# A change to a kernel

A Trainium2 kernel in raw Bass. Each change is traced through the code before it is run; then its result is given, and at the end why.

## The inputs

From the reference program:

~~~python
kernel_name = 'mk_conv_preact_d4_conv_nchw32_r4_dac04b'
~~~

The reference program's inputs, by name, type and shape:

~~~text
x: float32 [16, 32, 64, 64]
L0_conv_weight: float32 [32, 32, 3, 3]
L0_conv_bias: float32 [32]
L1_conv_weight_ih: float32 [96, 96]
L1_conv_bias_ih: float32 [96]
L1_conv_weight_hh: float32 [96, 32]
L1_conv_bias_hh: float32 [96]
L2_conv_w_real: float32 [32, 32, 16, 16]
L2_conv_w_imag: float32 [32, 32, 16, 16]
L3_conv_kernel_re: float32 [32, 32, 64, 33]
L3_conv_kernel_im: float32 [32, 32, 64, 33]
L3_conv_bias: float32 [32, 1, 1]
~~~

## The kernel

This version passes the check below. Parts that the changes do not touch are left out, as marked.

~~~python
import numpy as np
import concourse.bass as bass
from concourse import mybir
from contextlib import ExitStack
F32 = mybir.dt.float32
ALU = mybir.AluOpType
ACT = mybir.ActivationFunctionType
B, C, H, W = 16, 32, 64, 64
HM = 4
H4 = H // HM
P = HM * C
ROWS = H4 * W
KW = W // 2
NYQ = W // 2 + 1
PADK = NYQ + 1
MODES = 16
GB = 4
NG = B // GB
TILE = 2 * HM * B
XT = 2 * B
CHUNK_T = 16
CHUNK = CHUNK_T * XT
NCHUNK = 2 * H * 4 // CHUNK_T
PLANES = 3 * HM * B
EPS = 1e-5
WARM_X, WARM_CONV_NORM, WARM_SCAN_END, WARM_OPERAND, WARM_SQUARES, WARM_NORM = 6, 8, 8, 16, 8, 16
def constants():
# ... lines 28 to 32 left out
    group = np.kron(np.ones((HM, HM)), np.kron(np.eye(C // 2), np.ones((2, 2)))) / (2 * HM)
    fw = np.zeros((2, W, 2, 2, PADK))
    k = np.arange(NYQ)
    at = np.where(k < KW, 8 * (k // 8) + 2 * (k % 4) + (k // 4) % 2, KW)
    for b in range(2):
        fw[b][:, 0, b, at] = cos[:, :NYQ]
        fw[b][:, 1, b, at] = -sin[:, :NYQ]
    fh = np.stack([np.stack([cos, -sin], 1), np.stack([sin, cos], 1)])
    j = np.arange(H)
    row = 4 * (2 * (j // 8) + j % 2) + (j // 2) % 4
# ... lines 43 to 49 left out
    iw = np.concatenate([np.kron(np.eye(2), back_r), np.kron(np.eye(2), back_i)])
    parts = dict(ident=ident, fw=fw.reshape(P, -1), fh=fh.reshape(P, -1), ih=ih, iw=iw)
    return group.astype(np.float32), {k: v.astype(np.float32) for k, v in parts.items()}
KEPT_COLS = dict(ident=P, ih=P, iw=2 * W)
FORWARD_COLS = dict(fw=4 * PADK, fh=2 * H)
def program(nc, x, conv_w, conv_b, scan_wi, scan_wh, scan_b, w2, w3, w9, out_b, group_d, const_d, out):
    ctx = ExitStack()
    with ctx:
        def sem(name):
            return ctx.enter_context(nc.semaphore(name))
        def sb(name, cols):
            return ctx.enter_context(nc.sbuf_tensor(name, [P, cols], F32))
        image = sb("image", B * ROWS)
        spec = sb("spec", 2 * H * 4 * XT)
        work = sb("work", B * ROWS + 256)
        kept = sb("kept", sum(KEPT_COLS.values()))
# ... lines 66 to 72 left out
        psum = ctx.enter_context(nc.psum_tensor("psum", [P, 8, 512], F32))
        cm = {}
        for buf, widths in ((kept, KEPT_COLS), (forward_m, FORWARD_COLS)):
            at = 0
            for k, n in widths.items():
                cm[k] = buf[:, at:at + n]
                at += n
        at = [0]
        def sm(n):
            at[0] += n
            return small[:, at[0] - n:at[0]]
# ... lines 84 to 99 left out
        bias_s = sm(6)
        PADW = W + 2
        upper = [spec[:, i * H4 * PADW:(i + 1) * H4 * PADW] for i in range(2)]
        lower = [spec[:, (2 + i) * H4 * PADW:(3 + i) * H4 * PADW] for i in range(2)]
        HB = B * H4 // 2
        off = 4 * H4 * PADW
        def scan_buf():
            nonlocal off
            off += HB
            return spec[:, off - HB:off]
        state = [scan_buf() for _ in range(2)]
        upper_e = spec[:, off:off + 4 * HB]
        lower_e = spec[:, off + 4 * HB:off + 8 * HB]
        off += 8 * HB
        def edges_of(h, parity):
            at_ = (2 * parity + h) * HB
            return upper_e[:, at_:at_ + HB], lower_e[:, at_:at_ + HB]
        gr, gz, pre1, pre2, keep, mix = [[scan_buf() for _ in range(2)] for _ in range(6)]
        gn = [psum[:, 4 * h + 2, HB:2 * HB] for h in range(2)]
        bias_z = spec[:, off:off + 4 * C]
        columns = work[:, 0:B * ROWS]
        stage = work[:, 0:4096]
        by_w = work[:, 4096:8192]
        by_h = work[:, 8192:8192 + C * 4 * PADK]
        w2_m = work[:, 12544:16640]
        diag = [work[:, i * CHUNK_T * PLANES:(i + 1) * CHUNK_T * PLANES] for i in range(4)]
        w3_m = [w2_m[:, 1024 * i:1024 + 1024 * i] for i in range(4)]
        spec9 = conv_m[:, 0:16 * XT]
        squares = [diag[3][:, CHUNK * (i + 1):CHUNK * (i + 2)] for i in range(4)] \
            + [scan_m[:, CHUNK * (i % 2):CHUNK * (i % 2) + CHUNK] for i in range(4)]
        l2_copy = diag[3][:, 0:CHUNK]
        nyq = matrices[:, 0:2 * H * B]
        t_sum = psum[:, 6, :]
        t_pool = matrices[:, 2 * H * B:2 * H * B + H * B // 2]
        ystage = work[:, 0:4096]
        by_kh = work[:, 4096:8192]
        by_kw = work[:, 8192:12288]
        x_first = [sem(f"x_first{u}") for u in range(GB)]
        x_in = [None] + [sem(f"x_in{j}") for j in range(1, NG)]
        conv_w_in, scan_w_in, group_in, const_in = map(sem, ("conv_w_in", "scan_w_in", "group_in", "const_in"))
        conv_b_in, small_in = sem("conv_b_in"), sem("small_in")
        w2_in = sem("w2_in")
        w3_in = [sem(f"w3_in{i}") for i in range(4)]
        conv_zeroed, scan_zeroed, pads_zeroed, eps_set = map(sem, ("conv_zeroed", "scan_zeroed", "pads_zeroed", "eps_set"))
        table_in = sem("table_in")
        half0, half1 = sem("half0"), sem("half1")
        carried = sem("carried")
        stat0, stat1 = sem("stat0"), sem("stat1")
        sum0, sum1 = sem("sum0"), sem("sum1")
        dev0, dev1 = sem("dev0"), sem("dev1")
        norm_act, norm_pool = sem("norm_act"), sem("norm_pool")
        conv_done, conv_added = sem("conv_done"), sem("conv_added")
        columns_ready, last_columns = sem("columns_ready"), sem("last_columns")
        bias_spread, bias_turned, bias_written = map(sem, ("bias_spread", "bias_turned", "bias_written"))
        cur_first = [sem(f"cur_first{h}") for h in range(2)]
        cur_in = [sem(f"cur_in{parity}") for parity in range(2)]
        state_ready = [sem(f"state_ready{h}") for h in range(2)]
        sedge_ready = [sem(f"sedge_ready{h}") for h in range(2)]
        h_sum = [sem(f"h_sum{h}") for h in range(2)]
        lower_ready = [sem(f"lower_ready{h}") for h in range(2)]
        r_sum, z_sum, n_sum = [[sem(f"{g}_sum{h}") for h in range(2)] for g in "rzn"]
        r_gate, z_gate, n_gate = [[sem(f"{g}_gate{h}") for h in range(2)] for g in "rzn"]
        reset_done = [sem(f"reset_done{h}") for h in range(2)]
        pre_ready = [sem(f"pre_ready{h}") for h in range(2)]
        keep_ready = [sem(f"keep_ready{h}") for h in range(2)]
        mix_ready = [sem(f"mix_ready{h}") for h in range(2)]
        added = [sem(f"added{h}") for h in range(2)]
        staged = [sem(f"staged{q}") for q in range(2)]
        t_done, t_act, t_dve = sem("t_done"), sem("t_act"), sem("t_dve")
        w_done, w_act, w_dve = sem("w_done"), sem("w_act"), sem("w_dve")
        h_done, h_act, h_dve = sem("h_done"), sem("h_act"), sem("h_dve")
        half2 = sem("half2")
        stat2, sum2, dev2 = sem("stat2"), sem("sum2"), sem("dev2")
        stat3, sum3, dev3 = sem("stat3"), sem("sum3"), sem("dev3")
        diag_zeroed = sem("diag_zeroed")
        l2_pos, l2_pool, l2_neg = sem("l2_pos"), sem("l2_pool"), sem("l2_neg")
        l2_done, l2_moved = sem("l2_done"), sem("l2_moved")
        l2_added, l2_pool_added = sem("l2_added"), sem("l2_pool_added")
        sq_done, sq_summed = sem("sq_done"), sem("sq_summed")
        pos_ready, pos_pool, neg_ready = sem("pos_ready"), sem("pos_pool"), sem("neg_ready")
        mix_done, y_moved = sem("mix_done"), sem("y_moved")
        nyq_moved, sym, sym_pool = sem("nyq_moved"), sem("sym"), sem("sym_pool")
        ystaged = sem("ystaged")
        a_done, a_act, a_dve = sem("a_done"), sem("a_act"), sem("a_dve")
        b_done, b_act, b_dve = sem("b_done"), sem("b_act"), sem("b_dve")
        c_done, image_done = sem("c_done"), sem("image_done")
        stored = sem("stored")
        def steps_mean(n):
            return 1 + n + 2
        def steps_var(n):
            return steps_mean(n) + 3
        def steps_all(n):
            return steps_var(n) + 2
        KGN = steps_all(GB)
        EXTRA0 = steps_all(1) + steps_all(GB - 1) - KGN
        HALF_ADDED = 4 + 15 - 4
        L2_ADDED = 3 + 2 * HALF_ADDED
        STAT3 = 12
        ENERGY = 8.0 / (H * W) ** 2
        ds = bass.ds
        def images(j, n=GB):
            return image[:, ds(j * (GB * ROWS), n * ROWS)]
        def sc0_ready(j, u):
            return steps_all(1) if j is None and u == 0 else EXTRA0 + KGN * (1 if j is None else j + 1)
        def rows_of(buf, u):
            return buf[u % 2].rearrange("p (h w) -> p h w", w=PADW)[:, :, 1:1 + W]
        def source(j, u):
            return image[:, ds(j * (GB * ROWS) + u * ROWS, ROWS)].rearrange("p (h w) -> p h w", w=W)
        def to_cols(op, j, u, cols, *func, **kw_):
            dst = columns.rearrange("p (w b h) -> p w b h", b=B, h=H4)[:, cols, ds(j * GB + u, 1), :] \
                .rearrange("p w o h -> p (o h) w")
            src = image[:, ds(j * (GB * ROWS) + u * ROWS, ROWS)].rearrange("p (h w) -> p h w", w=W)[:, :, cols]
            return op(dst, src, *func, **kw_)
        def to_stage(copy, j, q, *func, rows_=slice(0, H4)):
            src = images(j)[:, q * 2 * ROWS:(q + 1) * 2 * ROWS].rearrange("p (b h w) -> p b h w", b=2, w=W)
            dst = stage[:, q * 2 * ROWS:(q + 1) * 2 * ROWS].rearrange("p (h b w) -> p b h w", b=2, w=W)
            return copy(dst[:, :, rows_], src[:, :, rows_], *func)
        def by_channel(copy, dst, n, *func):
            to = dst.rearrange("p (c m e) -> p m c e", m=P, e=2)[:, 16 * n:16 * n + 16]
            return copy(to, psum[:, n, :].rearrange("p (m c e) -> p m c e", m=16, e=2), *func)
        def to_by_h(copy, k, q, ri, *func):
            banks, chans = (2, 3) if k < 5 else (1, 2)
            at_ = (2 * k + 4) % 8
            src = psum[H * q:H * q + H, at_:at_ + banks, 0:4 * PADK * chans] \
                .rearrange("p n (c r m e) -> p n c r m e", c=chans, r=2, e=2)[:, :, :, ri]
            dst = by_h[H * ri:H * ri + H, :].rearrange("p (q m c e) -> p q m c e", q=2, c=C, e=2) \
                [:, q, :, 6 * k:6 * k + banks * chans].rearrange("p m (n c) e -> p n c m e", n=banks)
            return copy(dst, src, *func)
        def to_spectrum(copy, j, n, *func):
            if n < 8:
                g, t = n // 4, n % 4
                src = psum[:, n, :].rearrange("p (b r k) -> p b r k", b=GB, r=2)
                dst = spec[:, :].rearrange("p (g k t r b) -> p g t b r k", g=2, k=H, t=4, r=2)
                dst = dst[:, g, t, ds(j * GB, GB)]
            else:
                src = psum[:, 0, 0:2 * 16 * GB].rearrange("p (b r k) -> p b r k", b=GB, r=2)
                dst = spec9.rearrange("p (k r b) -> p b r k", k=16, r=2)[:, ds(j * GB, GB)]
            return copy(dst, src, *func)
        rstd_bank = psum[:, 5, 256:256 + B]
        def positive(multiply, slot, m, columns_, dev):
            src = columns_[C * m:C * m + C, :].rearrange("p (t r b) -> p t r b", r=2, b=B)
            dst = diag[slot][C * m:C * m + C, :].rearrange("p (t k q b) -> p t k q b", k=3, q=4, b=B)[:, :, 1:3, m, :]
            scale = dev[C * m:C * m + C, :].unsqueeze(1).unsqueeze(1).broadcast_to([C, CHUNK_T, 2, B])
            return multiply(dst, src, scale, ALU.mult)
        def negated(multiply, slot, m, columns_, dev):
            src = columns_[C * m:C * m + C, :].rearrange("p (t r b) -> p t r b", r=2, b=B)[:, :, 1]
            dst = diag[slot][C * m:C * m + C, :].rearrange("p (t k q b) -> p t k q b", k=3, q=4, b=B)[:, :, 0, m, :]
            scale = dev[C * m:C * m + C, :].unsqueeze(1).broadcast_to([C, CHUNK_T, B])
            return multiply(dst, src, scale, ALU.mult)
        def negative(activation, slot, m):
            d = diag[slot][C * m:C * m + C, :].rearrange("p (t k q b) -> p t k q b", k=3, q=HM, b=B)
            return activation(d[:, :, 0, m, :], d[:, :, 2, m, :], ACT.Copy, scale=-1.0)
        def chunk(c):
            return spec[:, ds(c * CHUNK, CHUNK)]
        def low_result(t, m, half):
            return psum[C * t:C * t + C, 2 * half:2 * half + 2, :] \
                .rearrange("p n (k r q b) -> p (n k) r q b", k=4, r=2, q=4)[:, :, :, m, :]
        def low_copy(m, half):
            return l2_copy[C * m:C * m + C, half * CHUNK // 2:(half + 1) * CHUNK // 2] \
                .rearrange("p (k r b) -> p k r b", r=2, b=B)
        def add_low(add, t, m, half):
            res = low_copy(m, half) if t == 3 else low_result(t, m, half)
            low = spec[C * m:C * m + C, 2 * half * CHUNK:2 * (half + 1) * CHUNK] \
                .rearrange("p (k t r b) -> p k t r b", t=4, r=2, b=B)[:, :, t]
            return add(low, low, res, ALU.add)
        ON_POOL = [(3, m) for m in range(HM)]
        def symmetrise_step(add, ri, half_b, t_buf, k):
            part = slice(half_b * (B // 2), (half_b + 1) * (B // 2))
            y0 = spec[0:C, 0:H * 4 * XT].rearrange("p (k r q b) -> p k r q b", r=2, q=4, b=B)[:, :, ri, 0, part]
            n32 = nyq[0:C, :].rearrange("p (r k b) -> p r k b", r=2, b=B)[:, 1 - ri, :, part]
            ts = t_buf[0:C, :].rearrange("p (k b) -> p k b", b=B // 2)
            back_ = slice(H - 1, 0, -1)
            mirror = ALU.add if ri == 0 else ALU.subtract
            if k == 0:
                return add(ts[:, 1:H], y0[:, 1:H], y0[:, back_], mirror)
            if k == 1:
                return add(ts[:, 0:1], y0[:, 0:1], y0[:, 0:1], mirror)
            if k == 2:
                return add(ts, ts, n32, ALU.subtract if ri == 0 else ALU.add)
            if k == 3:
                return add(y0[:, 1:H], ts[:, 1:H], n32[:, back_], ALU.add)
            return add(y0[:, 0:1], ts[:, 0:1], n32[:, 0:1], ALU.add)
        BY_ACT, BY_DVE = (0, 1, 3, 4, 6, 7), (2, 5)
        T_ORDER = (4, 6, 0, 2, 5, 7, 1, 3)
        def to_kw(copy, k, x_, ri, *func):
            src = psum[H * x_:H * x_ + H, 2 * k:2 * k + 2, :].rearrange("p n (o r h e) -> p (n o) r h e", o=4, r=2, e=2)[:, :, ri]
            dst = by_kw[H * ri:H * ri + H, :].rearrange("p (x h o e) -> p x o h e", x=2, o=C, e=2)[:, x_, 8 * k:8 * k + 8]
            return copy(dst, src, *func)
        block = ctx.enter_context(nc.Block())
        @block.sync
        def _(sp):
            for u in range(GB):
                sp.dma_start(image[:, u * ROWS:(u + 1) * ROWS], x[:, u * ROWS:(u + 1) * ROWS]).then_inc(x_first[u], 16)
            sp.wait_ge(conv_w_in, 16 * 6)
            for j in range(1, NG):
                sp.dma_start(images(j), x[:, j * GB * ROWS:(j + 1) * GB * ROWS]).then_inc(x_in[j], 16)
            sp.wait_ge(scan_zeroed, 1)
            sv = scan_m[:, :].rearrange("p (k m) -> p k m", m=P)
            for hi in range(HM):
                lo, up = max(0, hi - 1), min(HM, hi + 2)
                sp.dma_start(sv[C * hi:C * hi + C, 0:3, C * lo:C * up],
                             scan_wi[:, :, C * (lo - hi + 1):C * (up - hi + 1)]).then_inc(scan_w_in, 16)
                sp.dma_start(sv[C * hi:C * hi + C, 3:5, C * hi:C * hi + C], scan_wh[:, 0:2]).then_inc(scan_w_in, 16)
                sp.dma_start(sv[C * hi:C * hi + C, 6, C * hi:C * hi + C], scan_wh[:, 2]).then_inc(scan_w_in, 16)
# ... lines 304 to 307 left out
            SIDES = ((upper_e, slice(0, P // 2)), (lower_e, slice(P // 2, P)))
            def first_current(h):
                for e, q in SIDES:
                    sp.dma_start(e[q, 2 * HB + h * HB:2 * HB + (h + 1) * HB],
                                 columns[q, 2 * HB + h * HB:2 * HB + (h + 1) * HB]).then_inc(cur_first[h], 16)
            def current(w, parity):
                for e, q in SIDES:
                    sp.dma_start(e[q, parity * 2 * HB:(parity + 1) * 2 * HB],
                                 columns[q, ds(w * (2 * HB), 2 * HB)]).then_inc(cur_in[parity], 16)
            sp.wait_ge(pads_zeroed, 12)
            sp.wait_ge(columns_ready, B // 2)
# ... lines 319 to 339 left out
            with sp.Fori(1, NCHUNK // 4) as q:
                for i in range(4):
                    sp.wait_ge(mix_done, q * 4 + (i - 2))
                    slot = (i + 1) % 4
                    sp.dma_start(w3_m[slot], w3[:, ds(q * 4096 + i * 1024, 1024)]).then_inc(w3_in[slot], 16)
            with sp.Fori(0, NG - 1) as j:
                sp.wait_ge(image_done, j * 16 + 16)
                sp.dma_start(out[:, ds(j * (GB * ROWS), GB * ROWS)], images(j)).then_inc(stored, 16)
            last = (NG - 1) * GB * ROWS
            for i in range(4):
# ... lines 350 to 354 left out
        def _(pool):
            pool.dma_start(group_m[:, :], group_d).then_inc(group_in, 16)
            for hm in range(HM):
                q = slice(C * hm, C * hm + C)
                pool.dma_start(bias_c[q, :], conv_b).then_inc(conv_b_in, 16)
            for hm in range(HM):
                q = slice(C * hm, C * hm + C)
                pool.dma_start(bias_o[q, :], out_b).then_inc(small_in, 16)
                pool.dma_start(bias_s[q, :], scan_b).then_inc(small_in, 16)
            nc.gpsimd.memset(scan_m[:, :], 0.0).then_inc(scan_zeroed, 1)
            def normalise_parts(j, u, first=False):
# ... lines 366 to 368 left out
                up, lo, x_ = rows_of(upper, u), rows_of(lower, u), source(j, u)
                parts = ((slice(P - C, P), up[P - C:P, 1:H4], x_[P - C:P, 0:H4 - 1]),
                         (slice(C, 2 * C), lo[C:2 * C], x_[C:2 * C]),
                         (slice(0, C), lo[0:C, 0:H4 - 1], x_[0:C, 1:H4]))
                for i, (q, to, of) in enumerate(parts):
                    before = 3 * (j * GB + u) + i
                    if before:
                        pool.wait_ge(norm_pool, before)
                    nc.gpsimd.tensor_scalar(to, of, sc0[j % 2][q, u:u + 1], sh0[j % 2][q, u:u + 1],
                                            ALU.mult, ALU.add).then_inc(norm_pool, 1)
            pool.wait_ge(scan_zeroed, 1)
# ... lines 380 to 385 left out
            def lower_edge(h, parity):
                return edges_of(h, parity)[1].rearrange("p (b h) -> p b h", h=H4)[0:C, :, 0:H4 - 1]
            def below(buf):
                return buf.rearrange("p (b h) -> p b h", h=H4)[0:C, :, 1:H4]
            def add_state(h, w):
                col = image[:, h * (B // 2 * ROWS):(h + 1) * (B // 2 * ROWS)] \
                    .rearrange("p (n w) -> p n w", w=W)[:, :, ds(w, 1)]
                nc.gpsimd.tensor_tensor(col, col, state[h].unsqueeze(2), ALU.add).then_inc(added[h], 1)
            def scan_step(h, w, parity):
                pool.wait_ge(keep_ready[h], w)
                pool.wait_ge(mix_ready[h], w)
                nc.gpsimd.tensor_tensor(lower_edge(h, parity), below(mix[h]), below(keep[h]),
                                        ALU.subtract).then_inc(lower_ready[h], 1)
                pool.wait_ge(state_ready[h], w + 1)
                add_state(h, w)
# ... lines 401 to 467 left out
            with pool.Fori(2, NG) as j:
                pool.wait_ge(a_done, j * 8)
                nc.gpsimd.tensor_copy(ystage.rearrange("p (n b) -> p n b", b=GB),
                                      spec[:, :].rearrange("p (n b) -> p n b", b=B)[:, :, ds(j * GB, GB)]
                                      ).then_inc(ystaged, 1)
        @block.tensor
        def _(pe):
            mm = nc.tensor.matmul
            cv = conv_m[:, :].rearrange("p (k m) -> p k m", m=P)
            sv = scan_m[:, :].rearrange("p (k m) -> p k m", m=P)
            def keep_warm(n, data):
                for _ in range(n):
                    mm(psum[:, 4, 0:P], data, data, start=True, stop=True)
            def sum0_of(lo, n, need):
                pe.wait_ge(stat0, need)
                mm(psum[:, 7, 2 * lo:2 * (lo + n)], group_m[:, :], mv0[:, 2 * lo:2 * (lo + n)],
                   start=True, stop=True).then_inc(sum0, 1)
            def sum1_of(lo, n, need):
                pe.wait_ge(stat1, need)
                mm(psum[:, 6, 2 * lo:2 * (lo + n)], group_m[:, :], mv1[:, 2 * lo:2 * (lo + n)],
                   start=True, stop=True).then_inc(sum1, 1)
            def conv_group(j, first, last):
                for u in range(GB):
# ... lines 491 to 495 left out
                    for half in range(2):
# ... lines 497 to 499 left out
                        for kx in range(3):
                            for i, rows_ in enumerate(both):
                                o = slice(i * (P // 2), (i + 1) * (P // 2))
                                last_mm = mm(psum[o, n % 4, :], cv[:, kx, o], rows_[:, 8 * half:8 * half + 8, kx:kx + W],
                                             start=kx == 0, stop=kx == 2)
                        last_mm.then_inc(conv_done, 1)
# ... lines 506 to 518 left out
            pe.wait_ge(bias_spread, 4)
            for g in range(4):
                for row in (C, 2 * C):
                    last = mm(psum[row:row + C, 5, P * g:P * g + P], bias_z[:, C * g:C * g + C], cm["ident"],
                              start=True, stop=True)
            last.then_inc(bias_turned, 1)
            conv_group(NG - 1, False, True)
            sum1_of(0, GB - 1, (NG - 1) * KGN + steps_mean(GB - 1))
            keep_warm(WARM_CONV_NORM, group_m)
            sum1_of(GB - 1, 1, (NG - 1) * KGN + steps_all(GB - 1) + steps_mean(1))
            keep_warm(WARM_CONV_NORM, group_m)
            HALVES = [slice(i * (P // 2), (i + 1) * (P // 2)) for i in range(2)]
            def from_state(h, w, g):
                if g == 0:
                    pe.wait_ge(state_ready[h], w)
                for o in HALVES:
                    mm(psum[o, 4 * h + g, 0:HB], sv[:, g, o], state[h], start=True, stop=False)
            def from_edges(h, g, parity, starts=False):
                for o, e in zip(HALVES, edges_of(h, parity)):
                    last = mm(psum[o, 4 * h + g, 0:HB], sv[:, 3 + g, o], e, start=starts, stop=True)
                return last
            def half_step(h, w, parity, nth):
                from_state(h, w, 0)
                from_state(h, w, 2)
                if nth is None:
                    pe.wait_ge(cur_first[h], 32)
                else:
                    pe.wait_ge(cur_in[parity], nth * 32)
                pe.wait_ge(sedge_ready[h], w)
                pe.wait_ge(lower_ready[h], w)
                from_edges(h, 0, parity).then_inc(r_sum[h], 1)
                from_edges(h, 3, parity, True).then_inc(h_sum[h], 1)
                from_edges(h, 2, parity).then_inc(n_sum[h], 1)
                from_state(h, w, 1)
                from_edges(h, 1, parity).then_inc(z_sum[h], 1)
            pe.wait_ge(scan_w_in, 16 * 14)
            pe.wait_ge(bias_written, 2)
            pe.wait_ge(conv_added, 2 * B)
            half_step(0, 1, 1, None)
            pe.wait_ge(stat1, (NG - 1) * KGN + steps_all(GB - 1) + steps_all(1))
            half_step(1, 1, 1, None)
            with pe.Fori(0, (W - 4) // 4) as i:
                for k in range(4):
                    for h in range(2):
                        half_step(h, i * 4 + (k + 2), k % 2, i * 2 + (k // 2 + 1))
            for w in (W - 2, W - 1):
                for h in range(2):
                    half_step(h, w, w % 2, w // 2)
            bw = by_w.rearrange("p (c m e) -> p m c e", m=P, e=2)
            bh = by_h.rearrange("p (b k c e) -> p b e k c", b=GB, c=C, e=2)
            sg = stage.rearrange("p (q h b w) -> p q h b w", q=2, b=2, w=W)
            pe.wait_ge(const_in, 32)
            pe.wait_ge(r_gate[1], W - 1)
            keep_warm(WARM_SCAN_END, cm["ident"])
            for h in range(2):
                pe.wait_ge(z_gate[h], W - 1)
                pe.wait_ge(pre_ready[h], W - 1)
            def transposes(j, first=False):
                for n in range(8):
                    if first and n % 2 == 0 and n < 4:
                        pe.wait_ge(staged[0], 1 + n // 2)
                    elif n % 4 == 0:
                        pe.wait_ge(staged[n // 4], j + (2 if n == 0 else 1))
                    if not first and n % 2 == 0:
                        pe.wait_ge(w_act, j * 12 + (n - 6))
                        pe.wait_ge(w_dve, j * 12 + (n - 6))
                    for i in range(4):
                        h4 = 4 * (n % 4) + i
                        last = nc.tensor.transpose(psum[:, n, P * i:P * i + P], sg[:, n // 4, h4, :, :], cm["ident"])
                    last.then_inc(t_done, 1)
            def over_w(j, first):
                pe.wait_ge(t_act, j * 6 + 6)
                pe.wait_ge(t_dve, j * 2 + 2)
                for k in range(6):
                    if not first and k < 3:
                        pe.wait_ge(h_act, j * 6 + (k - 2))
                        if k < 2:
                            pe.wait_ge(h_dve, j * 3 + (k - 1))
                    if k >= 4:
                        pe.wait_ge(w_act, j * 12 + 2 * (k - 3))
                        pe.wait_ge(w_dve, j * 12 + 2 * (k - 3))
                    for c in range(6 * k, min(6 * k + 6, C)):
                        last = mm(psum[:, (c // 3 + 4) % 8, 4 * PADK * (c % 3):4 * PADK * (c % 3) + 4 * PADK],
                                  bw[:, :, c // 2, c % 2], cm["fw"],
                                  start=True, stop=True)
                    last.then_inc(w_done, 1)
            def over_h(j, last_group=False):
                pe.wait_ge(w_act, j * 12 + 12)
                pe.wait_ge(w_dve, j * 12 + 12)
                for n in range(8):
                    if not last_group:
                        if n in BY_DVE:
                            pe.wait_ge(t_dve, j * 2 + (3 + BY_DVE.index(n)))
                        else:
                            pe.wait_ge(t_act, j * 6 + (7 + BY_ACT.index(n)))
                    for b in range(GB):
                        last = mm(psum[:, n, 2 * H * b:2 * H * b + 2 * H], bh[:, b, n % 2, 4 * (n // 2):4 * (n // 2) + 4], cm["fh"],
                                  start=True, stop=True)
                    last.then_inc(h_done, 1)
                if last_group:
                    pe.wait_ge(h_act, j * 6 + 2)
                    pe.wait_ge(stat2, B + 2)
                    mm(psum[:, 1, 0:2 * B], group_m, mv, start=True, stop=True).then_inc(sum2, 1)
                pe.wait_ge(h_act, j * 6 + 1)
                fh = cm["fh"].rearrange("p (r k) -> p r k", r=2)
                for b in range(GB):
                    for q in range(4):
                        last = mm(psum[C * q:C * q + C, 0, 32 * b:32 * b + 32], bh[:, b, 0, KW // 2],
                                  fh[:, :, 16 * q:16 * q + 16], start=True, stop=True)
                last.then_inc(h_done, 1)
            transposes(0, True)
            over_w(0, True)
            transposes(1)
            over_h(0)
            with pe.Fori(1, NG - 1) as j:
                over_w(j, False)
                transposes(j + 1)
                over_h(j)
            over_w(NG - 1, False)
            over_h(NG - 1, True)
            def tiles(weights, planes, bank, done, starts=True):
                wt = weights.rearrange("p (t r o) -> p t r o", r=2, o=C)
                pl = planes.rearrange("p (t m) -> p t m", m=PLANES)
                for k in range(CHUNK_T // 4):
                    for r, from_, to in ((0, 64, 192), (1, 0, 128)):
                        for q in range(4):
                            o = psum[C * q:C * q + C, bank, TILE * k:TILE * k + TILE]
                            t = 4 * k + q
                            last = mm(o, wt[:, t, r, :], pl[:, t, from_:to], start=starts and k == 0 and r == 0,
                                      stop=r == 1, skip_group_check=True)
                last.then_inc(done, 1)
            def sum_squares(s_):
                pe.wait_ge(sq_done, s_ + 2 + s_ // 4)
                mm(psum[:, 6 + s_ // 4, :], group_m, squares[s_], start=s_ % 4 == 0, stop=s_ % 4 == 3
                   ).then_inc(sq_summed, 1)
            pe.wait_ge(h_act, 6 * NG - 1)
            keep_warm(WARM_OPERAND, cm["ident"])
            pe.wait_ge(w2_in, 16)
            for c in range(4):
                pe.wait_ge(l2_pos, 3 * (c + 1))
                pe.wait_ge(l2_pool, 2 * (c + 1))
                pe.wait_ge(l2_neg, 3 * (c + 1))
                tiles(w2_m[:, 1024 * c:1024 * c + 1024], diag[c % 2], c, l2_done)
            for s_ in range(4):
                sum_squares(s_)
            pe.wait_ge(stat3, 1)
            mm(psum[:, 5, 0:B], group_m, delta, start=True, stop=True).then_inc(sum3, 1)
            for s_ in range(4, 8):
                if s_ == 6:
                    keep_warm(WARM_SQUARES, cm["ident"])
                sum_squares(s_)
            keep_warm(WARM_NORM, cm["ident"])
            def mix(s_, slot, bank, weights_in, y_needed, starts=True):
                pe.wait_ge(w3_in[slot], weights_in)
                pe.wait_ge(pos_ready, s_ * 3 + 3)
                pe.wait_ge(pos_pool, s_ * 2 + 2)
                pe.wait_ge(neg_ready, s_ * 3 + 3)
                if y_needed is not None:
                    pe.wait_ge(y_moved, y_needed)
                tiles(w3_m[slot], diag[slot], bank, mix_done, starts)
# ... lines 679 to 688 left out
            def back_transposes(j, first):
                if first:
                    src = spec[:, :].rearrange("p (g k r q b) -> p g k r q b", g=2, k=H, r=2, q=4)
                    pe.wait_ge(nyq_moved, 8)
                    pe.wait_ge(sym, 10)
                    pe.wait_ge(sym_pool, 10)
                else:
                    src = ys
                    pe.wait_ge(ystaged, j + 1)
                for i_, n in enumerate(T_ORDER if first else range(8)):
# ... lines 699 to 704 left out
                    for i in range(4):
                        last = nc.tensor.transpose(psum[:, n, P * i:P * i + P], src[:, g, :, :, i, b], cm["ident"])
                    last.then_inc(a_done, 1)
            def back(j, first, last_group=False):
                pe.wait_ge(a_act, j * 6 + 6)
                pe.wait_ge(a_dve, j * 2 + 2)
                for n in range(8):
                    if not first:
                        pe.wait_ge(image_done, j * 16 + (2 * n - 14))
                    for i in range(4):
                        last = mm(psum[:, n, P * i:P * i + P], kh[:, :, 2 * n + i // 2, i % 2], cm["ih"],
                                  start=True, stop=True)
                    last.then_inc(b_done, 1)
# ... lines 718 to 721 left out
                for n in range(8):
# ... lines 723 to 727 left out
                    for i in range(2):
                        for x_ in range(2):
                            at_ = 256 * i + 128 * x_
                            last = mm(psum[:, n, at_:at_ + 128], kwv[:, x_, n, i], cm["iw"], start=True, stop=True)
                    last.then_inc(c_done, 1)
            back_transposes(0, True)
# ... lines 734 to 738 left out
        def _(act):
            a = nc.scalar.activation
            def deviation(d, v_, lo, n, stat_sem, need, dev_sem):
                act.wait_ge(stat_sem, need)
                a(d[:, lo:lo + n], v_[:, lo:lo + n], ACT.Sqrt, bias=eps_c).then_inc(dev_sem, 1)
            def normalise(j, u, first=False):
                act.wait_ge(stat0, sc0_ready(None if first else j, u))
                if not (first and u < 2):
                    act.wait_ge(conv_done, j * 8 + 2 * (u - 1))
                up, lo, x_ = rows_of(upper, u), rows_of(lower, u), source(j, u)
                for to, of, q in ((up, x_, slice(0, P - C)), (lo, x_, slice(2 * C, P))):
                    a(to[q], of[q], ACT.Identity, scale=sc0[j % 2][q, u:u + 1], bias=sh0[j % 2][q, u:u + 1]).then_inc(norm_act, 1)
            def to_columns(j, images_):
                for u in images_:
                    to_cols(a, j, u, slice(0, W), ACT.Identity, scale=sc1[:, u:u + 1],
                            bias=sh1[:, u:u + 1]).then_inc(columns_ready, 1)
            def conv_group(j, first, last):
# ... lines 756 to 773 left out
            for hi in range(HM):
                lo, up = max(0, hi - 1), min(HM, hi + 2)
                act.dma_start(cv[C * hi:C * hi + C, 0:3, C * lo:C * up],
                              conv_w[:, :, C * (lo - hi + 1):C * (up - hi + 1)]).then_inc(conv_w_in, 16)
# ... lines 778 to 789 left out
            turned = psum[:, 5, 0:4 * P].rearrange("p (k m) -> p k m", m=P)
            for row, o in ((C, slice(P // 2, P)), (2 * C, slice(0, P // 2))):
                a(sv[row:row + C, 3:7, o], turned[row:row + C, :, o], ACT.Copy).then_inc(bias_written, 1)
            conv_group(NG - 1, False, True)
# ... lines 794 to 800 left out
            act.wait_ge(stat1, before + steps_all(1))
            to_cols(a, NG - 1, GB - 1, slice(0, W // 2), ACT.Identity, scale=sc1[:, GB - 1:GB],
                    bias=sh1[:, GB - 1:GB]).then_inc(columns_ready, 1)
            def state_edges(h, w, parity):
                act.wait_ge(state_ready[h], w + 1)
                s = state[h].rearrange("p (b h) -> p b h", h=H4)
                up = edges_of(h, parity)[0].rearrange("p (b h) -> p b h", h=H4)
                a(up[P - C:P, :, 1:H4], s[P - C:P, :, 0:H4 - 1], ACT.Copy).then_inc(sedge_ready[h], 1)
            def reset_gate(h, w):
                act.wait_ge(r_sum[h], w)
                a(gr[h], psum[:, 4 * h, 0:HB], ACT.Sigmoid).then_inc(r_gate[h], 1)
            def update_gate(h, w):
                act.wait_ge(z_sum[h], w)
                a(gz[h], psum[:, 4 * h + 1, 0:HB], ACT.Sigmoid).then_inc(z_gate[h], 1)
            def candidate(h, w):
                act.wait_ge(pre_ready[h], w)
                a(gn[h], pre2[h], ACT.Tanh).then_inc(n_gate[h], 1)
            def scan_step(w, parity):
                reset_gate(0, w)
                state_edges(1, w - 1, parity)
                update_gate(0, w)
                candidate(0, w)
                reset_gate(1, w)
                state_edges(0, w, 1 - parity)
                update_gate(1, w)
                candidate(1, w)
# ... lines 827 to 834 left out
            for i in range(2):
                to_stage(a, 0, 0, ACT.Copy, rows_=slice(8 * i, 8 * i + 8)).then_inc(staged[0], 1)
            act.wait_ge(added[1], W)
            def move_by_w(j):
                for i, n in enumerate(BY_ACT):
                    act.wait_ge(t_done, j * 8 + (n + 1))
                    by_channel(a, by_w, n, ACT.Copy).then_inc(t_act, 1)
            def forward(j, last_group=False):
                for k in range(6):
# ... lines 844 to 862 left out
            def square(s_):
                if s_ >= 6:
                    act.wait_ge(sq_summed, s_ - 1)
                buf = squares[s_]
                a(buf, chunk(s_ % 4), ACT.Square).then_inc(sq_done, 1)
                if s_ % 4 == 0:
                    act.wait_ge(sq_done, s_ + 1 + s_ // 4)
                    a(buf[0:C, 0:B], buf[0:C, 0:B], ACT.Copy, scale=0.5).then_inc(sq_done, 1)
# ... lines 871 to 890 left out
            def negatives(s_, slot):
                for m in range(3):
                    act.wait_ge(pos_ready, s_ * 3 + (m + 1))
                    negative(a, slot, m).then_inc(neg_ready, 1)
            def move_y(c, i, need):
                act.wait_ge(mix_done, need)
                a(chunk(c), psum[:, i, :], ACT.Copy).then_inc(y_moved, 1)
            def move_nyquist(t):
                src = psum[C * t:C * t + C, 4, :].rearrange("p (k r q b) -> p r q k b", k=4, r=2, q=4)
                dst = nyq[0:C, :].rearrange("p (r q k t b) -> p r q k t b", r=2, q=4, k=4, b=B)
                for ri in range(2):
                    a(dst[:, ri, :, :, t], src[:, ri], ACT.Copy).then_inc(nyq_moved, 1)
            def full(q, with_nyquist=False):
                for i in range(4):
                    if with_nyquist:
                        move_nyquist(i)
                    negatives(q * 4 + (i + 1), (i + 1) % 4)
                    if i == 0:
                        move_y(q * 4 - 1, 3, q * 4 + 1)
                    else:
                        move_y(q * 4 + (i - 1), i - 1, q * 4 + (i + 1))
# ... lines 912 to 923 left out
            def move_transposes(j, order):
                for i, n in enumerate(order):
                    if i in BY_ACT:
                        act.wait_ge(a_done, j * 8 + (i + 1))
                        by_channel(a, by_kh, n, ACT.Copy).then_inc(a_act, 1)
            def move_kh(j):
                for k in range(4):
                    act.wait_ge(b_done, j * 8 + (2 * k + 2))
                    for ri in range(2):
                        to_kw(a, k, 0, ri, ACT.Copy).then_inc(b_act, 1)
            yv = ystage.rearrange("p (n b) -> p n b", b=GB)
            sv_ = spec[:, :].rearrange("p (n b) -> p n b", b=B)
            move_transposes(0, T_ORDER)
            a(yv[:, 0:512], sv_[:, 0:512, GB:2 * GB], ACT.Copy).then_inc(ystaged, 1)
# ... lines 938 to 942 left out
        def _(dve):
            v = nc.vector
            def chain(norm, lo, n, base):
                half_sem, stat_sem, sum_sem, dev_sem, bnv, mv_, gs_, sq_, var_, dev_in, bank, scale, shifted = norm
                cols = slice(lo, lo + n)
                m = mv_.rearrange("p (u k) -> p u k", k=2)[:, cols]
                g = gs_.rearrange("p (u k) -> p u k", k=2)[:, cols]
                q = sq_[:, cols]
                count = [0]
                def step(ins):
                    count[0] += 1
                    ins.then_inc(stat_sem, 1)
                def settle():
                    dve.wait_ge(stat_sem, base + count[0])
                def to_mean(halves):
                    dve.wait_ge(half_sem, halves)
                    step(v.memset(q, 0.0))
                    for u in range(lo, lo + n):
                        step(v.bn_aggr(mv_[:, 2 * u:2 * u + 2], bnv[:, 12 * u:12 * u + 12]))
                    settle()
                    step(v.tensor_tensor(q, m[:, :, 0], m[:, :, 0], ALU.mult))
                    settle()
                    step(v.tensor_tensor(m[:, :, 1], m[:, :, 1], q, ALU.add))
                    assert count[0] == steps_mean(n)
                def to_var(sums):
                    dve.wait_ge(sum_sem, sums)
                    step(v.tensor_copy(gs_[:, 2 * lo:2 * (lo + n)], psum[:, bank, 2 * lo:2 * (lo + n)]))
                    settle()
                    step(v.tensor_tensor(q, g[:, :, 0], g[:, :, 0], ALU.mult))
                    settle()
                    step(v.tensor_tensor(var_[:, cols], g[:, :, 1], q, ALU.subtract))
                    assert count[0] == steps_var(n)
                def to_scale(devs):
                    dve.wait_ge(dev_sem, devs)
                    step(v.reciprocal(scale[:, cols], dev_in[:, cols]))
                    settle()
                    step(v.scalar_tensor_tensor(out=shifted[:, cols], in0=g[:, :, 0], scalar=-1.0, in1=scale[:, cols],
                                                op0=ALU.mult, op1=ALU.mult))
                    settle()
                    assert count[0] == steps_all(n)
# ... lines 983 to 985 left out
            def half_stats(bnv, half_sem, j, u, halves=(0, 1)):
                for k in [2 * u + half for half in halves]:
                    at_ = 6 * (k % 8)
                    v.bn_stats(bnv[:, at_:at_ + 6],
                               image[:, ds(j * (GB * ROWS) + 512 * k, 512)]).then_inc(half_sem, 1)
            def add_conv(j, u, halves=(0, 1)):
                for half in halves:
                    dve.wait_ge(conv_done, j * 8 + (2 * u + half + 1))
                    part = image[:, ds(j * (GB * ROWS) + (2 * u + half) * 512, 512)]
                    v.scalar_tensor_tensor(out=part, in0=psum[:, (2 * u + half) % 4, :], scalar=bias_c[:, 0:1],
                                           in1=part, op0=ALU.add, op1=ALU.add).then_inc(conv_added, 1)
# ... lines 997 to 1074 left out
            one[2](NG + 1)
            to_cols(v.tensor_scalar, NG - 1, GB - 1, slice(W // 2, W), sc1[:, GB - 1:GB], sh1[:, GB - 1:GB],
                    ALU.mult, ALU.add).then_inc(last_columns, 1)
            for h in range(2):
# ... lines 1079 to 1081 left out
            def new_state(h, w):
# ... lines 1083 to 1089 left out
                dve.wait_ge(lower_ready[h], w)
                v.scalar_tensor_tensor(out=keep[h], in0=gz[h], scalar=1.0, in1=columns[:, ds(w * (2 * HB) + h * HB, HB)],
                                       op0=ALU.subtract, op1=ALU.mult).then_inc(keep_ready[h], 1)
                dve.wait_ge(n_gate[h], w)
# ... lines 1094 to 1107 left out
            def step2(ins):
                n2[0] += 1
                ins.then_inc(stat2, 1)
            def settle2():
                dve.wait_ge(stat2, n2[0])
            m16 = mv.rearrange("p (b k) -> p b k", k=2)
            g16 = gs.rearrange("p (b k) -> p b k", k=2)
            def mean_of_all():
                dve.wait_ge(half2, 32)
                for b in range(B):
                    step2(v.bn_aggr(mv[:, 2 * b:2 * b + 2], bn[:, 12 * b:12 * b + 12]))
                settle2()
                step2(v.tensor_tensor(sq, m16[:, :, 0], m16[:, :, 0], ALU.mult))
                settle2()
                step2(v.tensor_tensor(m16[:, :, 1], m16[:, :, 1], sq, ALU.add))
                assert n2[0] == B + 2
            def variance_of_all():
                dve.wait_ge(sum2, 1)
                step2(v.tensor_copy(gs, psum[:, 1, 0:2 * B]))
                settle2()
                step2(v.tensor_tensor(sq, g16[:, :, 0], g16[:, :, 0], ALU.mult))
                settle2()
                step2(v.tensor_tensor(var, g16[:, :, 1], sq, ALU.subtract))
                assert n2[0] == B + 5
            def move_by_w(j):
                for n in BY_DVE:
                    dve.wait_ge(t_done, j * 8 + (n + 1))
                    by_channel(v.tensor_copy, by_w, n).then_inc(t_dve, 1)
            def forward(j, last_group=False):
                for k in range(6):
# ... lines 1138 to 1142 left out
                for k in range(8):
                    v.bn_stats(bn[:, ds(j * 48 + 6 * k, 6)],
                               image[:, ds(j * (GB * ROWS) + 512 * k, 512)]).then_inc(half2, 1)
                    if not last_group and k in (3, 5, 7):
                        dve.wait_ge(h_done, j * 9 + (k + 1))
# ... lines 1148 to 1164 left out
            settle2()
            dc = spec[0:C, 0:B]
            step2(v.tensor_tensor(dc, dc, shift[0:C, :], ALU.subtract))
            step2(v.tensor_scalar(neg_rstd, rstd, -1.0, None, ALU.mult))
# ... lines 1169 to 1177 left out
            res = psum[:, 0:4, :].rearrange("p n (k r q b) -> p (n k) r q b", k=4, r=2, q=4)
            col0 = spec[0:C, 0:H * 4 * XT].rearrange("p (k t r b) -> p k t r b", t=4, r=2, b=B)[:, :, 0]
            o = res[0:C, :, :, 0, :]
            for half_ in range(2):
# ... lines 1182 to 1190 left out
                lo, hi = (1, 8) if half_ == 0 else (8, MODES)
                for sign, ri, dst in ((0.5, 0, col0[:, lo:hi, 0, :]), (0.5, 1, col0[:, lo:hi, 1, :]),
                                      (0.5, 0, col0[:, H - lo:H - hi:-1, 0, :]),
                                      (-0.5, 1, col0[:, H - lo:H - hi:-1, 1, :])):
                    v.scalar_tensor_tensor(out=dst, in0=o[:, lo:hi, ri, :], scalar=sign, in1=dst,
                                           op0=ALU.mult, op1=ALU.add).then_inc(l2_added, 1)
                for t in range(3):
# ... lines 1198 to 1201 left out
            def step3(ins):
                n3[0] += 1
                ins.then_inc(stat3, 1)
            def settle3():
                dve.wait_ge(stat3, n3[0])
# ... lines 1207 to 1231 left out
            def positives(s_, slot, columns_, need):
                if need is not None:
                    dve.wait_ge(mix_done, need)
                for m in range(3):
                    positive(v.tensor_tensor, slot, m, columns_, rstd_bank).then_inc(pos_ready, 1)
            def full(q):
                for i in range(4):
                    positives(None, (i + 1) % 4, chunk(q * 4 + i), q * 4 + (i - 2))
            def symmetrise(ri, half_b, before):
                for k in range(5):
                    if k >= 2:
                        dve.wait_ge(sym, before + min(k, 3))
                    symmetrise_step(v.tensor_tensor, ri, half_b, t_sum, k).then_inc(sym, 1)
                dve.wait_ge(sym, before + 5)
# ... lines 1246 to 1257 left out
            def move_transposes(j, order):
                for i, n in enumerate(order):
                    if i in BY_DVE:
                        dve.wait_ge(a_done, j * 8 + (i + 1))
                        by_channel(v.tensor_copy, by_kh, n).then_inc(a_dve, 1)
            def move_kh(j):
                for k in range(4):
                    dve.wait_ge(b_done, j * 8 + (2 * k + 2))
                    for ri in range(2):
                        to_kw(v.tensor_copy, k, 1, ri).then_inc(b_dve, 1)
            def add_result(j):
                for n in range(8):
                    dve.wait_ge(c_done, j * 8 + (n + 1))
                    for i in range(2):
                        part = images(j).rearrange("p (b h w) -> p h b w", b=GB, w=W)[:, 2 * n + i]
                        res = psum[:, n, 256 * i:256 * i + 256].rearrange("p (b w) -> p b w", b=GB)
                        v.scalar_tensor_tensor(out=part, in0=res, scalar=bias_o[:, 0:1], in1=part,
                                               op0=ALU.add, op1=ALU.add).then_inc(image_done, 1)
            yv = ystage.rearrange("p (n b) -> p n b", b=GB)
            sv_ = spec[:, :].rearrange("p (n b) -> p n b", b=B)
            move_transposes(0, T_ORDER)
            dve.wait_ge(y_moved, NCHUNK)
# ... lines 1280 to 1286 left out
def kernel(x, L0_conv_weight, L0_conv_bias, L1_conv_weight_ih, L1_conv_bias_ih, L1_conv_weight_hh,
# ... lines 1288 to 1290 left out
    def rows(a, n=P):
        return np.ascontiguousarray(a).reshape(n, -1)
# ... lines 1293 to 1309 left out
    args = [nc.dram_tensor(f"{n}_dram", a.shape, F32, kind="ExternalInput").ap() for n, a in arrays.items()]
    args.append(nc.dram_tensor("out_dram", [P, B * ROWS], F32, kind="ExternalOutput").ap())
# ... lines 1312 to 1316 left out
~~~

## The check

Each version is built for the chip and then run in the instruction-level simulator with its race detector on. The run must end, and the outputs must be finite and agree with the reference within bounds. A version can fail by a data race, a semaphore race, a deadlock, NaN or inf, wrong values, a read of memory that it has not written, or a refusal by the build. The simulator fills memory that was never written with NaN and refuses most reads of bytes that still belong to an earlier tile.

## Change 1, to the kernel above

~~~diff
--- before.py
+++ after.py
@@ -586,6 +586,7 @@
                         h4 = 4 * (n % 4) + i
                         last = nc.tensor.transpose(psum[:, n, P * i:P * i + P], sg[:, n // 4, h4, :, :], cm["ident"])
                     last.then_inc(t_done, 1)
+            fw = cm["fw"].rearrange("p (r b k) -> p b r k", r=2, b=2)
             def over_w(j, first):
                 pe.wait_ge(t_act, j * 6 + 6)
                 pe.wait_ge(t_dve, j * 2 + 2)
@@ -598,9 +599,11 @@
                         pe.wait_ge(w_act, j * 12 + 2 * (k - 3))
                         pe.wait_ge(w_dve, j * 12 + 2 * (k - 3))
                     for c in range(6 * k, min(6 * k + 6, C)):
-                        last = mm(psum[:, (c // 3 + 4) % 8, 4 * PADK * (c % 3):4 * PADK * (c % 3) + 4 * PADK],
-                                  bw[:, :, c // 2, c % 2], cm["fw"],
-                                  start=True, stop=True)
+                        to = psum[:, (c // 3 + 4) % 8, 4 * PADK * (c % 3):4 * PADK * (c % 3) + 4 * PADK] \
+                            .rearrange("p (r b k) -> p b r k", r=2, b=2)
+                        for b in range(2):
+                            rows_ = slice(W * b, W * b + W)
+                            last = mm(to[:, b], bw[rows_, :, c // 2, c % 2], fw[rows_, b], start=True, stop=True)
                     last.then_inc(w_done, 1)
             def over_h(j, last_group=False):
                 pe.wait_ge(w_act, j * 12 + 12)
~~~

### Trace

1. The diff, hunk by hunk.
- Hunk 1 adds a TensorE-side view `fw` of `cm["fw"]` as `p b r k`, with r=2, b=2, k=PADK=34. It adds no instruction.
- Hunk 2, in `over_w`, replaces one K=128 matmul per channel with two K=64 matmuls. They read `bw[rows_, ...]` and `fw[rows_, b]` on partitions 0-63 (b=0) and 64-127 (b=1), and write `to[:, b]` in bank `(c // 3 + 4) % 8`. `w_done` is incremented on the last one. No waits change.

2. Are the values the same? `constants` builds `fw = np.zeros((2, W, 2, 2, PADK))` and fills only `fw[b][:, 0, b, at]` and `fw[b][:, 1, b, at]`. After `reshape(P, -1)`, partition = 64·b + w and column = 68·r + 34·b' + k, nonzero only for b' = b. The old output column (r, b', k) summed over 128 rows, of which only rows 64·b' to 64·b'+63 met nonzero entries. The new matmul for b contracts exactly those rows. The arithmetic agrees.

3. Shapes and coverage. `bw[rows_, :, c // 2, c % 2]` is [64, 128], so M=128. `fw[rows_, b]` is [64, 2, 34], N=68. `to[:, b]` is [128, 2, 34]. For c=0: bank 4, b=0 writes columns 0-33 and 68-101, b=1 writes 34-67 and 102-135. For c=14: bank (4+4)%8=0, base 272, up to column 407. For c=31: bank (10+4)%8=6, base 136, up to 271. Together the pair fills the same 136 columns as before, within 512, so `to_by_h` reads only written columns.

4. Operand legality. Both operands start at partition 0 or both at 64, and the output starts at partition 0. The Trainium skill, "TensorE: Matmul & The Clock Gate", says the tile position's row follows the start partition of the SBUF operands and allows 0/32/64/96. The tiles are therefore (0, 0) and (64, 0), both legal positions. All operands are fp32 in SBUF or PSUM, and later dims step within the row.

5. Who writes the bytes read? `by_w` is written by `by_channel` and guarded by `pe.wait_ge(t_act, j * 6 + 6)` and `pe.wait_ge(t_dve, j * 2 + 2)`: 6 and 2 at j=0, 24 and 8 at j=3. `cm["fw"]` sits behind `pe.wait_ge(const_in, 32)`; its loading DMA is among the lines left out. The new reads are subsets of the old reads under the same waits.

6. Written-bits. Every matmul has `start=True, stop=True`. The b=1 matmul clears the bits of the bank but leaves data, then overwrites its own columns. Nothing accumulates in this bank, so the b=0 results stay readable.

7. Semaphore counts. `last.then_inc(w_done, 1)` still fires once per k, six per group. `last` is the b=1 matmul of the final channel (c=5 for k=0, c=31 for k=5). Matmuls start and end in program order by the TensorE page named in step 4, so that increment also covers the earlier ones. The waiters in `forward` are left out; the counts they see do not change.

8. Neighbours on TensorE: can the two halves share a bank at once? For c=0, the b=0 matmul is on rows 0-63 and the b=1 matmul follows directly on rows 64-127. Both write bank 4, all 128 partitions, hence all four quadrants. The loop `for b in range(2)` holds no wait and no increment between them. Next, c=1, b=0 returns to rows 0-63, again bank 4, then c=2; six alternating matmuls hit one bank. Step 7's order of starts and ends does not separate them, since matmuls in distinct row groups run concurrently, starting a few nanoseconds apart. The Trainium skill, "PSUM — Partial Sum Buffer", states that different row tiles may not access one bank at the same time, that software must synchronise them, and that two such writes into one bank × quadrant were measured to raise the collision error from four fp32 columns per matmul upward. Here each writes 68 columns; disjoint columns do not help, as the rule goes by bank and quadrant. The old matmul spanned all 128 rows, so no pair of row tiles existed. No printed line closes this.

9. Remaining places. `transposes(1)` and `over_h` keep their waits on `w_act` and `w_dve`, so reuse of banks across engines is ordered as before. No SBUF or PSUM space is added.

10. Weighing. Values, bounds, written-bits and counts close in steps 2 to 7. The one fault is the unsynchronised pair of row-tile writes to bank 4 at `over_w(0, True)`, c=0, present on every schedule because no semaphore stands between the two. A build refusal of the strided operands is possible but rests on no stated rule. The forecast is a data race in the form of a PSUM bank conflict.

Verdict before the run: it fails with a data race (chance of passing: 17 in 100).

### Result

The version failed with a data race.

~~~text
PsumBankConflict: PSUM bank conflict (core 0): PE WRITE(psum) and the earlier PE WRITE(psum) both use PSUM bank 4, partitions 0-31, and nothing orders them: the earlier instruction is PE instruction #2037 and engine PE is only synchronized with PE instructions through #2036. PSUM collision: two Tensor Engine matmuls from different row tiles (stationary operands at SBUF partitions 0 and 64, tiling mode 64x128) write the same PSUM bank quadrant (partitions 0-127 and 0-127) without ordering. The PE array runs different row tiles of one tiling mode concurrently; on trn2 this is NRT error 1004 (PSUM_COLLISION) at 4 or more fp32 columns per matmul and silently wrong sums at 1-2 columns.
Prior Instruction I-1324 :  PE Matmult wait:S[t_dve]>=2 out=[dt.float32@psum_set+2048:[[4096, 128], [68, 2], [1, 34]]] in=[dt.float32@matrices_set:[[2560, 64], [68, 2], [1, 34]], dt.float32@work_set+4096:[[16640, 64], [2, 128]]] start_tensor_calc=True stop_tensor_calc=True tile_size=(64, 128) tile_position=(0, 0) 
Current Instruction I-1325 :  PE Matmult out=[dt.float32@psum_set+2082:[[4096, 128], [68, 2], [1, 34]]] in=[dt.float32@matrices_set+163874:[[2560, 64], [68, 2], [1, 34]], dt.float32@work_set+1069056:[[16640, 64], [2, 128]]] start_tensor_calc=True stop_tensor_calc=True tile_size=(64, 128) tile_position=(64, 0) 
~~~

## Trying a fix

Step 8 found this fault. The message's prior write at `psum_set+2048` is bank 4, column 0, from `b=0`; the current one at `psum_set+2082` is column 34, from `b=1`. Their tile positions are (0, 0) and (64, 0), and PE is synchronized only through #2036, short of #2037.

~~~diff
--- before.py
+++ after.py
@@ -168,4 +168,5 @@
         t_done, t_act, t_dve = sem("t_done"), sem("t_act"), sem("t_dve")
         w_done, w_act, w_dve = sem("w_done"), sem("w_act"), sem("w_dve")
+        w_half = sem("w_half")
         h_done, h_act, h_dve = sem("h_done"), sem("h_act"), sem("h_dve")
         half2 = sem("half2")
@@ -599,9 +600,12 @@
                         pe.wait_ge(w_act, j * 12 + 2 * (k - 3))
                         pe.wait_ge(w_dve, j * 12 + 2 * (k - 3))
-                    for c in range(6 * k, min(6 * k + 6, C)):
-                        to = psum[:, (c // 3 + 4) % 8, 4 * PADK * (c % 3):4 * PADK * (c % 3) + 4 * PADK] \
-                            .rearrange("p (r b k) -> p b r k", r=2, b=2)
-                        for b in range(2):
-                            rows_ = slice(W * b, W * b + W)
+                    for b in range(2):
+                        rows_ = slice(W * b, W * b + W)
+                        if b == 1:
+                            last.then_inc(w_half, 1)
+                            pe.wait_ge(w_half, j * 6 + (k + 1))
+                        for c in range(6 * k, min(6 * k + 6, C)):
+                            to = psum[:, (c // 3 + 4) % 8, 4 * PADK * (c % 3):4 * PADK * (c % 3) + 4 * PADK] \
+                                .rearrange("p (r b k) -> p b r k", r=2, b=2)
                             last = mm(to[:, b], bw[rows_, :, c // 2, c % 2], fw[rows_, b], start=True, stop=True)
                     last.then_inc(w_done, 1)
~~~

For each `k`, all `b=0` writes finish before any `b=1` write starts. The next `k` uses other banks until `k` is 4, where `w_act` and `w_dve` guard the reuse. The new count rises six times per group, to 24, and each increment follows the previous wait on TensorE, so it neither deadlocks nor races. Every column keeps its single contraction. The remaining risk is a fault hidden behind the first, such as a conflict with neighbouring full-row matmuls, and it looks small. Chance of passing: 88 in 100.

The patched version passed the check.

The run confirms the order that `pe.wait_ge(w_half, j * 6 + (k + 1))` supplies and shows no second fault; the patched version was not run on a chip. The patch cures the fault and keeps both K=64 matmuls per channel. It gives up overlap between the two row tiles inside one `k`; `b=1` of one `k` may still overlap `b=0` of the next, in other banks. No other printed place needs mending.

## Why change 1 failed

The rule stands in the message and in the Trainium skill, "PSUM — Partial Sum Buffer": different row tiles may not write one bank at once, and software must order them. Before the change, one matmul per channel spanned all 128 rows, so there was only one row tile and queue order sufficed.

The fault would show on a chip too: at 68 columns both sources give error 1004 (not run on a chip).

The trace in hindsight. The forecast of the trace was right, and step 8 decided it. The doubt in step 10 about a build refusal of the strided operands is settled: both matmuls were built and reached the simulator, and the patched version uses the same operand views, which also bears out the value argument of step 2 in simulation. Step 5 rested on the left-out load of `cm["fw"]` and step 7 on the left-out waiters in `forward`; both said so.

To carry over. When a K=128 matmul is split into matmuls whose operands start at different SBUF partitions, check whether any two of them from different row tiles of one tiling mode, adjacent or not, write the same PSUM bank and quadrant; disjoint columns and program order do not separate them, while different banks do, or a wait between them on the completion increment of the earlier matmul or of a matmul queued after it and before the wait.
